# A change to a kernel

A Trainium2 kernel in raw Bass. Each change is traced through the code before it is run; then its result is given, and at the end why.

## The inputs

From the reference program:

~~~python
kernel_name = 'mk_adj_ffn_d1_adj_r2_b4e8ac'
~~~

The reference program's inputs, by name, type and shape:

~~~text
x: float32 [128, 64, 128]
adj: float32 [128, 64, 64]
L0_gnn_W_rel: float32 [128, 128]
L0_gnn_b_rel: float32 [128]
L0_gnn_W_root: float32 [128, 128]
L0_gnn_ln_gamma: float32 [128]
L0_gnn_ln_beta: float32 [128]
L0_ffn_Wg: float32 [8, 128]
L0_ffn_bg: float32 [8]
L0_ffn_W1: float32 [8, 512, 128]
L0_ffn_b1: float32 [8, 512]
L0_ffn_W2: float32 [8, 128, 512]
L0_ffn_b2: float32 [8, 128]
~~~

## The kernel

This version passes the check below.

~~~python
import concourse.bass as bass
import concourse.mybir as mybir
from contextlib import ExitStack
F32 = mybir.dt.float32
F16 = mybir.dt.float16
I32 = mybir.dt.int32
ACT = mybir.ActivationFunctionType
ALU = mybir.AluOpType
AXX = mybir.AxisListType.X
P = 128
E = 8
HID = 512
C = HID // P
TILES = 64
GT = 4
GW = GT * P
NQ = TILES // GT
GS = (8, 16, 16, 16, 8)
G = len(GS)
T0 = [sum(GS[:g]) for g in range(G + 1)]
Q0 = [t // GT for t in T0]
NS = [2 * s + E for s in GS]
S0 = [sum(NS[:g]) for g in range(G + 1)]
P0 = [s // 2 for s in S0]
NP = P0[G]
NC = NP // 2
TM, NSM = max(GS), max(NS)
BW = 2 * P
CW = 2 * BW
XR, YR = 4, 3
EPS = 1e-5
XS = 4.0
W1S = 32.0
W2S = 64.0
HS = XS * W1S
YS = HS * W2S
NEG = -3.0e38
K_ID, K_ONE, K_M, K_E, K_BREL, K_BG, K_DESC, K_FIRST, K_GAM, K_BET, K_END = (
    0, 128, 256, 384, 512, 640, 648, 656, 656 + NSM, 657 + NSM, 658 + NSM)
H_ID, H_NEG1, H_NEG2, H_TRI, H_ONE, H_B2M, H_END = 0, 128, 256, 384, 512, 640, 768
START = {6: 2, 7: 5, 8: 8, 9: 11, 10: 15, 11: 19, 12: 23, 13: 27, 14: 32, 15: 37}
STATS = {2: 0, 3: 9, 4: 27}
ROUTE = {1: 0, 2: 17, 3: 33, 4: 43}
COMBINE = {0: 24, 1: 26, 2: 60, 3: 62, 4: 64, 5: 66, 6: 78, 7: 80, 8: 82, 9: 83}
def turns(n, j, ring):
    return len(range(j, n, ring))
def group_of(n, starts):
    return max(g for g in range(G) if starts[g] <= n)
def build(nc, x, adj, wgn, w1, w2, b1, b2, kf, kh, out):
    ctx = ExitStack()
    with ctx:
        def sb(name, shape, dt=F32):
            return ctx.enter_context(nc.sbuf_tensor(name, shape, dt))
        def pb(name, dt=F32):
            return ctx.enter_context(nc.psum_tensor(name, [P, 512], dt))
        def sem(name):
            return ctx.enter_context(nc.semaphore(name))
        rows = [nc.dram_tensor(f"rows{b}", [P * NSM, P], F32, kind="Internal").ap() for b in range(2)]
        yrows = [nc.dram_tensor(f"yrows{g}", [P * NS[g], P], F32, kind="Internal").ap() for g in range(G)]
        rows_p = [rows[g % 2][0:P * NS[g], :].rearrange("(p b) d -> p (b d)", p=P) for g in range(G)]
        yrows_p = [r.rearrange("(p b) d -> p (b d)", p=P) for r in yrows]
        KF = sb("KF", [P, K_END])
        KH = sb("KH", [P, H_END], F16)
        WGN = sb("WGN", [P, 2 * P + E])
        WF = sb("WF", [P, 2 * P + E])
        AF = sb("AF", [P, P])
        X = sb("X", [P, TILES * P])
        ADJ = sb("ADJ", [P, 4 * GW])
        YG = [sb("YG0", [P, 2 * TM * P]), sb("YG1", [P, 2 * TM * P])]
        W1H = sb("W1H", [P, E * HID], F16)
        W1L = sb("W1L", [P, E * HID], F16)
        W2H = sb("W2H", [P, E * HID], F16)
        W2L = sb("W2L", [P, E * HID], F16)
        B2 = sb("B2", [P, E * P], F16)
        N4 = sb("N4", [P, 4 * GW])
        T4 = sb("T4", [P, 4 * GW])
        U4 = sb("U4", [P, 4 * GW])
        SCI, SHI = sb("SCI", [P, 2 * TILES]), sb("SHI", [P, 2 * TILES])
        SC1 = sb("SC1", [P, TILES])
        SCO, SHO = sb("SCO", [P, TILES]), sb("SHO", [P, TILES])
        STI, STO = sb("STI", [P, TM * 6]), sb("STO", [P, 2 * GT * 6])
        MEANI, MDIFI, VARI = sb("MEANI", [P, TM]), sb("MDIFI", [P, TM]), sb("VARI", [P, TM])
        MEANO, MDIFO, VARO = sb("MEANO", [P, 2 * GT]), sb("MDIFO", [P, 2 * GT]), sb("VARO", [P, 2 * GT])
        RAI, RTI = sb("RAI", [P, 2 * TM]), sb("RTI", [P, 2 * TM])
        RAO, RTO = sb("RAO", [P, 2 * GT]), sb("RTO", [P, 2 * GT])
        XHL = sb("XHL", [P, 2 * TM * 2 * P], F16)
        LG = sb("LG", [P, TILES * E])
        LG2 = sb("LG2", [P, TM * E])
        M1, M2, KM = sb("M1", [P, TM]), sb("M2", [P, TM]), sb("KM", [P, TM])
        EQ = sb("EQ", [P, TM * E])
        OH = sb("OH", [P, 2 * TM * E])
        DM, EX, DEN = sb("DM", [P, TM]), sb("EX", [P, TM]), sb("DEN", [P, TM])
        PR = sb("PR", [P, 2 * TILES])
        MK = sb("MK", [P, E * TM], F16)
        TOT, SC, POS = sb("TOT", [P, E * TM]), sb("SC", [P, E * TM]), sb("POS", [P, E * TM])
        CNT = sb("CNT", [P, E])
        CNI, PADI = sb("CNI", [P, E], I32), sb("PADI", [P, E], I32)
        PADF, PEND, SHF = sb("PADF", [P, E]), sb("PEND", [P, E]), sb("SHF", [P, E])
        SLF = sb("SLF", [P, 2 * TM])
        SLI, SLA, SLB = sb("SLI", [P, 2 * TM], I32), sb("SLA", [P, 2 * TM], I32), sb("SLB", [P, 2 * TM], I32)
        IDX = sb("IDX", [P, 2 * TILES], I32)
        BEF = sb("BEF", [1, NSM * (E - 1)])
        BES = sb("BES", [1, NSM])
        BEI = sb("BEI", [1, S0[G]], I32)
        XB = sb("XB", [P, XR * CW])
        YB = sb("YB", [P, YR * CW])
        XT = sb("XT", [P, 2 * 2 * BW], F16)
        HH = sb("HH", [P, 2 * C * BW], F16)
        HL = sb("HL", [P, 2 * C * BW], F16)
        B1R = XHL[:, :].bitcast(F32)
        B2F, BT = HL[:, :].bitcast(F32), HH[:, 0:E * P]
        ZW = NSM * P // 4
        ZERO = XB[:, 0:ZW]
        PH = [pb("PH0"), pb("PH1")]
        PX = pb("PX")
        PC = pb("PC")
        PY = [pb("PY0"), pb("PY1")]
        PA, PB = pb("PA"), pb("PB")
        WB = PX, *PY
        def banks(n):
            if n >= Q0[2]:
                return PA, PB, PC
            a, b = ((PA, PB), PH, (PA, PB), PH, (PA, PB), PY)[n]
            return a, b, b
        kf_in, wgn_in, kh_in = sem("kf_in"), sem("wgn_in"), sem("kh_in")
        x_in = [sem(f"x_in{g}") for g in range(G)]
        adj_zero, adj_in = sem("adj_zero"), [sem(f"adj_in{k}") for k in range(4)]
        w1_in, w2_in, b1_in, b2_in = sem("w1_in"), sem("w2_in"), sem("b1_in"), sem("b2_in")
        zero_made, zero_out = sem("zero_made"), [sem("zero_out0"), sem("zero_out1")]
        fold_made, fold_done, wf_made = sem("fold_made"), sem("fold_done"), sem("wf_made")
        w_done, whi_made, w_rest, wlo_made = sem("w_done"), sem("whi_made"), sem("w_rest"), sem("wlo_made")
        b2_zero, bt_made, b2_made = sem("b2_zero"), sem("bt_made"), sem("b2_made")
        dve_step, ones_made = sem("dve_step"), sem("ones_made")
        stats_made, sum_made = sem("stats_made"), sem("sum_made")
        h0_made, h0T_done, hT_made = sem("h0_made"), sem("h0T_done"), sem("hT_made")
        u_done, u_made, conv_done, conv_read = sem("u_done"), sem("u_made"), sem("conv_done"), sem("conv_read")
        scale_made, xn_made, xhi_made, xlo_made = sem("scale_made"), sem("xn_made"), sem("xhi_made"), sem("xlo_made")
        xnT_done, xnT_made, score_done, score_made = sem("xnT_done"), sem("xnT_made"), sem("score_done"), sem("score_made")
        gap_made, ex_made, mask_made, rank_done = sem("gap_made"), sem("ex_made"), sem("mask_made"), sem("rank_done")
        rank_used, slots_made, experts_made = sem("rank_used"), sem("slots_made"), sem("experts_made")
        scattered = [sem(f"scattered{g}") for g in range(G)]
        xb_in = [sem(f"xb_in{j}") for j in range(XR)]
        xT_done, xT_made = sem("xT_done"), sem("xT_made")
        ha_done, hb_done = sem("ha_done"), sem("hb_done")
        hia_made, hib_made, loa_made, lob_made = sem("hia_made"), sem("hib_made"), sem("loa_made"), sem("lob_made")
        y_done, y_made = sem("y_done"), sem("y_made")
        y_out = [sem(f"y_out{j}") for j in range(YR)]
        gathered = [sem(f"gathered{n}") for n in range(NQ)]
        combined, out_done = sem("combined"), sem("out_done")
        block = ctx.enter_context(nc.Block())
        def quad(t, n):
            return t[:, n % 4 * GW:(n % 4 + 1) * GW]
        def tile(t, k):
            return t[:, k * P:(k + 1) * P]
        def hi_lo(n):
            g = group_of(n, Q0)
            t = g % 2 * TM + (n - Q0[g]) * GT
            v = XHL[:, t * 2 * P:(t + GT) * 2 * P].rearrange("p (t s d) -> p s t d", s=2, d=P)
            return v[:, 0], v[:, 1]
        def chunk_cols(ch):
            g = group_of(2 * ch, P0)
            at = (2 * ch - P0[g]) * BW
            return g, slice(at, at + CW)
        @block.sync
        def _(sp):
            def load_adj(n):
                d = quad(ADJ, n).rearrange("p (t c) -> p t c", c=P)
                s = adj[:, n * GT * 64:(n + 1) * GT * 64].rearrange("p (t c) -> p t c", c=64)
                sp.dma_start(d[0:64, :, 0:64], s[0:64]).then_inc(adj_in[n % 4], 16)
                sp.dma_start(d[64:P, :, 64:P], s[64:P]).then_inc(adj_in[n % 4], 16)
            def load_x(g):
                a, b = T0[g] * P, T0[g + 1] * P
                sp.dma_start(X[:, a:b], x[:, a:b]).then_inc(x_in[g], 16)
            def load_rows(ch):
                g, c = chunk_cols(ch)
                if 2 * ch == P0[g]:
                    sp.wait_ge(scattered[g], 2 * GS[g] * 16)
                if ch >= XR:
                    sp.wait_ge(xT_done, 2 * (ch - XR) + 2)
                sp.dma_start(XB[:, ch % XR * CW:(ch % XR + 1) * CW], rows_p[g][:, c]).then_inc(xb_in[ch % XR], 16)
            def store_out(n):
                sp.wait_ge(combined, n + 1)
                sp.dma_start(out[:, n * GW:(n + 1) * GW], X[:, n * GW:(n + 1) * GW]).then_inc(out_done, 16)
            load_x(0)
            sp.dma_start(KF[:, :], kf[:, :]).then_inc(kf_in, 16)
            sp.dma_start(WGN[:, :], wgn[:, :]).then_inc(wgn_in, 16)
            sp.wait_ge(adj_zero, 1)
            load_adj(0)
            load_adj(1)
            load_x(1)
            sp.dma_start(KH[:, :], kh[:, :]).then_inc(kh_in, 16)
            load_adj(2)
            load_adj(3)
            for n in (4, 5):
                sp.wait_ge(conv_done, n - 3)
                load_adj(n)
            for b in range(2):
                sp.wait_ge(zero_out[b], 16)
            for ch in range(NC):
                load_rows(ch)
                for n, at in START.items():
                    if ch == at // 2 + 2:
                        sp.wait_ge(conv_done, n - 3)
                        load_adj(n)
                for n, at in COMBINE.items():
                    if ch == at // 2 + 6:
                        store_out(n)
            for n in range(NQ):
                if n not in COMBINE or COMBINE[n] // 2 + 6 >= NC:
                    store_out(n)
            sp.wait_ge(out_done, NQ * 16)
        @block.gpsimd
        def _(pool):
            nc.gpsimd.memset(ADJ[:, :], 0.0).then_inc(adj_zero, 1)
            nc.gpsimd.memset(ZERO, 0.0).then_inc(zero_made, 1)
            nc.gpsimd.memset(B2[:, :], 0.0).then_inc(b2_zero, 1)
            def scatter(g):
                pool.wait_ge(slots_made, g + 1)
                pool.wait_ge(xlo_made, Q0[g + 1])
                pool.wait_ge(xhi_made, Q0[g + 1])
                pool.wait_ge(zero_out[g % 2], 16)
                if g >= 2:
                    for j in range(XR):
                        pool.wait_ge(xb_in[j], 16 * turns(P0[g - 1] // 2, j, XR))
                for t in range(GS[g]):
                    for k in range(2):
                        col = 2 * T0[g] + k * GS[g] + t
                        src = (g % 2 * TM + t) * 2 * P
                        nc.gpsimd.indirect_dma_start(
                            rows[g % 2], bass.IndirectOffsetOnAxis(ap=IDX[:, col:col + 1], axis=0),
                            XHL[:, src:src + 2 * P].bitcast(F32), None).then_inc(scattered[g], 16)
            def gather(g):
                for j in range(YR):
                    pool.wait_ge(y_out[j], 16 * turns(P0[g + 1] // 2, j, YR))
                if g >= 2:
                    pool.wait_ge(combined, Q0[g - 1])
                for t in range(GS[g]):
                    for k in range(2):
                        col = 2 * T0[g] + k * GS[g] + t
                        dst = (t * 2 + k) * P
                        nc.gpsimd.indirect_dma_start(
                            YG[g % 2][:, dst:dst + P], None, yrows[g],
                            bass.IndirectOffsetOnAxis(ap=IDX[:, col:col + 1], axis=0)).then_inc(gathered[Q0[g] + t // GT], 16)
            scatter(0)
            scatter(1)
            gather(0)
            scatter(2)
            scatter(3)
            gather(1)
            scatter(4)
            gather(2)
            gather(3)
            gather(4)
            for n in range(NQ):
                pool.wait_ge(gathered[n], 2 * GT * 16)
        @block.vector
        def _(dve):
            steps = [0]
            def step(ins):
                ins.then_inc(dve_step, 1)
                steps[0] += 1
            def settle():
                dve.wait_ge(dve_step, steps[0])
            def once(ins):
                step(ins)
                settle()
            def guess(a, r, t):
                once(nc.vector.tensor_scalar(t.bitcast(I32), a.bitcast(I32), 1, None, ALU.logical_shift_right))
                once(nc.vector.tensor_scalar(r.bitcast(I32), t.bitcast(I32), -1.0, float(0x5F3759DF), ALU.mult, ALU.add))
            def newton(a, r, t):
                once(nc.vector.tensor_tensor(t, r, r, ALU.mult))
                once(nc.vector.scalar_tensor_tensor(t, t, -0.5, a, ALU.mult, ALU.mult))
                once(nc.vector.scalar_tensor_tensor(r, t, 1.5, r, ALU.add, ALU.mult))
            def moments(st, mean2, mdif, var):
                half = st.rearrange("p (k s) -> p s k", s=6)
                nc.vector.tensor_tensor(mean2, half[:, 1], half[:, 4], ALU.add)
                nc.vector.tensor_tensor(var, half[:, 2], half[:, 5], ALU.add)
                once(nc.vector.tensor_tensor(mdif, half[:, 1], half[:, 4], ALU.subtract))
                once(nc.vector.tensor_tensor(mdif, mdif, mdif, ALU.mult))
                once(nc.vector.scalar_tensor_tensor(var, mdif, P / 4.0, var, ALU.mult, ALU.add))
            def stats_in(g, i):
                if i == 0:
                    dve.wait_ge(x_in[g], 16)
                for k in range(GT * i, GT * i + GT):
                    step(nc.vector.bn_stats(STI[:, 6 * k:6 * k + 6], tile(X, T0[g] + k)))
            def scales_in_first(g):
                n = GS[g]
                settle()
                moments(STI[:, 0:6 * n], MEANI[:, 0:n], MDIFI[:, 0:n], VARI[:, 0:n])
                nc.vector.tensor_scalar(RAI[:, 0:n], VARI[:, 0:n], 1.0 / P, EPS, ALU.mult, ALU.add)
                once(nc.vector.tensor_scalar(RAI[:, n:2 * n], VARI[:, 0:n], (1.0 + EPS) / P, EPS * EPS, ALU.mult, ALU.add))
                a, r, t = RAI[:, 0:2 * n], SCI[:, 2 * T0[g]:2 * T0[g] + 2 * n], RTI[:, 0:2 * n]
                guess(a, r, t)
                newton(a, r, t)
            def scales_in_last(g):
                n, at = GS[g], 2 * T0[g]
                a, r, t = RAI[:, 0:2 * n], SCI[:, at:at + 2 * n], RTI[:, 0:2 * n]
                newton(a, r, t)
                newton(a, r, t)
                nc.vector.tensor_scalar(SC1[:, T0[g]:T0[g] + n], SCI[:, at:at + n], 1.0, None, ALU.add)
                for k in range(2):
                    ins = nc.vector.scalar_tensor_tensor(SHI[:, at + k * n:at + (k + 1) * n], MEANI[:, 0:n], -0.5,
                                                         SCI[:, at + k * n:at + (k + 1) * n], ALU.mult, ALU.mult)
                ins.then_inc(stats_made, 1)
                dve.wait_ge(stats_made, g + 1)
            def norm_in(n):
                g = group_of(n, Q0)
                if n >= 4:
                    dve.wait_ge(xnT_done, n - 3)
                    dve.wait_ge(xhi_made, n - 3)
                for k in range(GT):
                    t = n * GT + k
                    at = 2 * T0[g] + GS[g] + t - T0[g]
                    ins = nc.vector.tensor_scalar(quad(N4, n)[:, k * P:k * P + P - 1], X[:, t * P:t * P + P - 1],
                                                  SCI[:, at:at + 1], SHI[:, at:at + 1], ALU.mult, ALU.add)
                ins.then_inc(h0_made, 1)
            def residual(n):
                dve.wait_ge(conv_done, n + 1)
                dve.wait_ge(sum_made, n + 1)
                xv = X[:, n * GW:(n + 1) * GW]
                nc.vector.scalar_tensor_tensor(xv, banks(n)[0][:, :], 0.0, xv, ALU.max, ALU.add).then_inc(conv_read, 1)
                dve.wait_ge(conv_read, n + 1)
            def stats_out(n, i):
                for k in range(GT):
                    at = 6 * (GT * i + k)
                    step(nc.vector.bn_stats(STO[:, at:at + 6], tile(X, n * GT + k)))
            def scales_out_first(n, m):
                k = GT * m
                settle()
                moments(STO[:, 0:6 * k], MEANO[:, 0:k], MDIFO[:, 0:k], VARO[:, 0:k])
                once(nc.vector.tensor_scalar(RAO[:, 0:k], VARO[:, 0:k], 1.0 / P, EPS, ALU.mult, ALU.add))
                a, r, t = RAO[:, 0:k], SCO[:, n * GT:n * GT + k], RTO[:, 0:k]
                guess(a, r, t)
                newton(a, r, t)
            def scales_out_last(n, m):
                k = GT * m
                a, r, t = RAO[:, 0:k], SCO[:, n * GT:n * GT + k], RTO[:, 0:k]
                newton(a, r, t)
                newton(a, r, t)
                nc.vector.scalar_tensor_tensor(SHO[:, n * GT:n * GT + k], MEANO[:, 0:k], -0.5, r,
                                               ALU.mult, ALU.mult).then_inc(scale_made, m)
            def norm_out(n):
                dve.wait_ge(scale_made, n + 1)
                for k in range(GT):
                    t = n * GT + k
                    ins = nc.vector.tensor_scalar(quad(N4, n)[:, k * P:k * P + P - 1], X[:, t * P:t * P + P - 1],
                                                  SCO[:, t:t + 1], SHO[:, t:t + 1], ALU.mult, ALU.add)
                ins.then_inc(xn_made, 1)
            def split_low(n):
                dve.wait_ge(xhi_made, n + 1)
                hi, lo = hi_lo(n)
                nc.vector.scalar_tensor_tensor(lo, quad(N4, n).rearrange("p (t d) -> p t d", d=P), XS, hi,
                                               ALU.mult, ALU.subtract).then_inc(xlo_made, 1)
            def scores(n):
                dve.wait_ge(score_done, n + 1)
                src = banks(n)[0] if n < Q0[2] else PC
                nc.vector.tensor_copy(LG[:, n * GT * E:(n + 1) * GT * E], src[:, 0:GT * E]).then_inc(score_made, 1)
            def te(ap):
                return ap.rearrange("p (t e) -> p t e", e=E)
            def one_hot(m, src, top, oh):
                desc = KF[:, K_DESC:K_DESC + E].unsqueeze(1).to_broadcast([P, m, E])
                eq, km = te(EQ[:, 0:m * E]), KM[:, 0:m]
                once(nc.vector.tensor_reduce(top, te(src), AXX, ALU.max))
                once(nc.vector.tensor_tensor(eq, te(src), top.unsqueeze(2).to_broadcast([P, m, E]), ALU.is_equal))
                once(nc.vector.tensor_tensor(eq, eq, desc, ALU.mult))
                once(nc.vector.tensor_reduce(km, eq, AXX, ALU.max))
                once(nc.vector.tensor_tensor(te(oh), eq, km.unsqueeze(2).to_broadcast([P, m, E]), ALU.is_equal))
            def hots(m):
                return OH[:, 0:m * E], OH[:, TM * E:TM * E + m * E]
            def route_first(g):
                m = GS[g]
                dve.wait_ge(score_made, Q0[g + 1])
                one_hot(m, LG[:, T0[g] * E:T0[g + 1] * E], M1[:, 0:m], hots(m)[0])
            def route_second(g):
                m = GS[g]
                o1, o2 = hots(m)
                once(nc.vector.scalar_tensor_tensor(LG2[:, 0:m * E], o1, NEG, LG[:, T0[g] * E:T0[g + 1] * E], ALU.mult, ALU.add))
                one_hot(m, LG2[:, 0:m * E], M2[:, 0:m], o2)
                nc.vector.tensor_tensor(MK[:, 0:m * E].rearrange("p (e t) -> p t e", t=m), te(o1), te(o2),
                                        ALU.add).then_inc(mask_made, 1)
                nc.vector.tensor_tensor(DM[:, 0:m], M2[:, 0:m], M1[:, 0:m], ALU.subtract).then_inc(gap_made, 1)
            def route_slots(g):
                m = GS[g]
                tot, sc, pos = TOT[:, 0:m * E], SC[:, 0:m * E], POS[:, 0:m * E]
                def et(ap):
                    return ap.rearrange("p (e t) -> p e t", t=m)
                dve.wait_ge(rank_done, g + 1)
                once(nc.vector.tensor_copy(tot, PC[:, E * m:2 * E * m]))
                step(nc.vector.tensor_tensor_scan(sc, KF[:, K_ONE:K_ONE + E * m], tot, 0.0, ALU.mult, ALU.add))
                once(nc.vector.tensor_reduce(CNT[:, :], et(tot), AXX, ALU.add))
                step(nc.vector.tensor_tensor(pos, sc, tot, ALU.subtract))
                once(nc.vector.tensor_scalar(CNI[:, :], CNT[:, :], float(P - 1), None, ALU.add))
                step(nc.vector.tensor_tensor(pos, pos, PC[:, 0:E * m], ALU.add))
                once(nc.vector.tensor_scalar(PADI[:, :], CNI[:, :], 7, 7, ALU.logical_shift_right, ALU.logical_shift_left))
                once(nc.vector.tensor_copy(PADF[:, :], PADI[:, :]))
                once(nc.vector.tensor_tensor_scan(PEND[:, :], KF[:, K_ONE:K_ONE + E], PADF[:, :], 0.0, ALU.mult, ALU.add))
                once(nc.vector.tensor_tensor(SHF[:, :], PEND[:, :], PADF[:, :], ALU.subtract))
                once(nc.vector.tensor_tensor(SHF[:, :], SHF[:, :], CNT[:, :], ALU.add))
                once(nc.vector.tensor_tensor(SHF[:, :], SHF[:, :], et(sc)[:, :, m - 1], ALU.subtract))
                nc.vector.tensor_tensor(et(pos), et(pos), SHF[:, :].unsqueeze(2).to_broadcast([P, E, m]), ALU.add).then_inc(rank_used, 1)
                dve.wait_ge(rank_used, g + 1)
            def route_rows(g):
                m = GS[g]
                pos = POS[:, 0:m * E].rearrange("p (e t) -> p t e", t=m)
                eq, sli, sla, slb = te(EQ[:, 0:m * E]), SLI[:, 0:2 * m], SLA[:, 0:2 * m], SLB[:, 0:2 * m]
                for k in range(2):
                    once(nc.vector.tensor_tensor(eq, te(hots(m)[k]), pos, ALU.mult))
                    once(nc.vector.tensor_reduce(SLF[:, k * m:(k + 1) * m], eq, AXX, ALU.add))
                once(nc.vector.tensor_copy(sli, SLF[:, 0:2 * m]))
                step(nc.vector.tensor_scalar(sla, sli, P - 1, None, ALU.bitwise_and))
                once(nc.vector.tensor_scalar(slb, sli, 7, None, ALU.logical_shift_right))
                nc.vector.scalar_tensor_tensor(IDX[:, 2 * T0[g]:2 * T0[g + 1]], sla, float(NS[g]), slb,
                                               ALU.mult, ALU.add).then_inc(slots_made, 1)
            def route_blocks(g):
                m, b = GS[g], NS[g]
                bef = BEF[:, 0:b * (E - 1)].rearrange("p (b e) -> p b e", e=E - 1)
                once(nc.vector.tensor_tensor(bef, KF[0:1, K_FIRST:K_FIRST + b].unsqueeze(2).to_broadcast([1, b, E - 1]),
                                             PEND[0:1, 0:E - 1].unsqueeze(1).to_broadcast([1, b, E - 1]), ALU.is_ge))
                once(nc.vector.tensor_reduce(BES[:, 0:b], bef, AXX, ALU.add))
                nc.vector.tensor_scalar(BEI[:, S0[g]:S0[g + 1]], BES[:, 0:b], float(P), None, ALU.mult).then_inc(experts_made, 1)
                p1 = PR[:, 2 * T0[g]:2 * T0[g] + m]
                dve.wait_ge(ex_made, g + 1)
                once(nc.vector.tensor_scalar(DEN[:, 0:m], EX[:, 0:m], 1.0, None, ALU.add))
                once(nc.vector.reciprocal(p1, DEN[:, 0:m]))
                once(nc.vector.tensor_tensor(PR[:, 2 * T0[g] + m:2 * T0[g] + 2 * m], EX[:, 0:m], p1, ALU.mult))
            def low_half(p, h):
                dve.wait_ge((hia_made, hib_made)[h], p + 1)
                at = (p % 2 * 2 + h) * 2 * BW
                nc.vector.scalar_tensor_tensor(HL[:, at:at + 2 * BW], PH[h][:, :], 0.0, HH[:, at:at + 2 * BW],
                                               ALU.max, ALU.subtract).then_inc((loa_made, lob_made)[h], 1)
            def combine(n):
                g = group_of(n, Q0)
                dve.wait_ge(gathered[n], 2 * GT * 16)
                for e in range(2):
                    for k in range(GT):
                        t = n * GT + k
                        y = tile(YG[g % 2], (t - T0[g]) * 2 + e)
                        pr = 2 * T0[g] + e * GS[g] + t - T0[g]
                        ins = nc.vector.scalar_tensor_tensor(tile(X, t), y, PR[:, pr:pr + 1], tile(X, t), ALU.mult, ALU.add)
                        if e == 0:
                            step(ins)
                    if e == 0:
                        settle()
                ins.then_inc(combined, 1)
            nc.vector.memset(N4[:, :].rearrange("p (t d) -> p t d", d=P)[:, :, P - 1:P], 1.0).then_inc(ones_made, 1)
            dve.wait_ge(kf_in, 16)
            once(nc.vector.tensor_scalar(AF[:, :], KF[:, K_M:K_M + P], KF[:, K_GAM:K_GAM + 1], None, ALU.mult))
            nc.vector.tensor_copy(AF[:, P - 1:P], KF[:, K_BET:K_BET + 1]).then_inc(fold_made, 1)
            dve.wait_ge(ones_made, 1)
            for i in range(2):
                stats_in(0, i)
            scales_in_first(0)
            scales_in_last(0)
            norm_in(0)
            norm_in(1)
            for i in range(4):
                stats_in(1, i)
            scales_in_first(1)
            scales_in_last(1)
            norm_in(2)
            norm_in(3)
            def pair_of_quads(n):
                for i in range(2):
                    residual(n + i)
                    stats_out(n + i, i)
                scales_out_first(n, 2)
                scales_out_last(n, 2)
                norm_out(n)
                norm_out(n + 1)
            pair_of_quads(0)
            split_low(0)
            split_low(1)
            scores(0)
            scores(1)
            route_first(0)
            route_second(0)
            norm_in(4)
            norm_in(5)
            route_slots(0)
            route_rows(0)
            route_blocks(0)
            dve.wait_ge(bt_made, 1)
            nc.vector.scalar_tensor_tensor(B2[32:33, :], B2F[32:33, :], YS / 64.0, BT[32:33, :],
                                           ALU.mult, ALU.subtract).then_inc(b2_made, 1)
            pair_of_quads(2)
            split_low(2)
            split_low(3)
            scores(2)
            scores(3)
            pair_of_quads(4)
            split_low(4)
            split_low(5)
            scores(4)
            scores(5)
            for p in range(NP):
                for n, at in START.items():
                    if p == at + 5:
                        split_low(n)
                        scores(n)
                    if p == at + 2:
                        residual(n)
                    if p == at + 3:
                        scales_out_first(n, 1)
                    if p == at + 4:
                        scales_out_last(n, 1)
                low_half(p, 0)
                low_half(p, 1)
                for n, at in START.items():
                    if p == at + 2:
                        stats_out(n, 0)
                for g, at in STATS.items():
                    for i in range(GS[g] // GT):
                        if p == at + i // 2:
                            stats_in(g, i)
                    if p == at + 2:
                        scales_in_first(g)
                        scales_in_last(g)
                for g, at in ROUTE.items():
                    if p == at:
                        route_first(g)
                    if p == at + 1:
                        route_second(g)
                    if p == at + 2:
                        route_slots(g)
                        route_rows(g)
                    if p == at + 3:
                        route_blocks(g)
                for n, at in COMBINE.items():
                    if p == at:
                        combine(n)
            for n in range(NQ):
                if n not in COMBINE:
                    combine(n)
        @block.scalar
        def _(act):
            def h0_make(n):
                g = group_of(n, Q0)
                act.wait_ge(stats_made, g + 1)
                act.wait_ge(xnT_done, n - 3)
                act.wait_ge(xlo_made, n - 3)
                for k in range(GT):
                    t = n * GT + k
                    at = 2 * T0[g] + GS[g] + t - T0[g]
                    ins = nc.scalar.activation(quad(N4, n)[:, k * P:k * P + P - 1], X[:, t * P:t * P + P - 1], ACT.Identity,
                                               bias=SHI[:, at:at + 1], scale=SCI[:, at:at + 1])
                ins.then_inc(h0_made, 1)
            def plus_norm(n):
                g = group_of(n, Q0)
                act.wait_ge(stats_made, g + 1)
                act.wait_ge(h0_made, n + 1)
                for k in range(GT):
                    t = n * GT + k
                    at = 2 * T0[g] + t - T0[g]
                    ins = nc.scalar.activation(tile(X, t), tile(X, t), ACT.Identity, bias=SHI[:, at:at + 1], scale=SC1[:, t:t + 1])
                ins.then_inc(sum_made, 1)
            def norm_out(n):
                act.wait_ge(scale_made, n + 1)
                for k in range(GT):
                    t = n * GT + k
                    ins = nc.scalar.activation(quad(N4, n)[:, k * P:k * P + P - 1], X[:, t * P:t * P + P - 1], ACT.Identity,
                                               bias=SHO[:, t:t + 1], scale=SCO[:, t:t + 1])
                ins.then_inc(xn_made, 1)
            def hT_copy(n):
                act.wait_ge(h0T_done, n + 1)
                if n >= 4:
                    act.wait_ge(score_done, n - 3)
                nc.scalar.copy(quad(T4, n), banks(n)[0][:, :]).then_inc(hT_made, 1)
            def u_copy(n):
                act.wait_ge(u_done, n + 1)
                nc.scalar.copy(quad(U4, n), banks(n)[1][:, :]).then_inc(u_made, 1)
            def split_high(n):
                act.wait_ge(xn_made, n + 1)
                g = group_of(n, Q0)
                if g >= 2:
                    act.wait_ge(scattered[g - 2], 2 * GS[g - 2] * 16)
                nc.scalar.activation(hi_lo(n)[0], quad(N4, n).rearrange("p (t d) -> p t d", d=P), ACT.Copy,
                                     scale=XS).then_inc(xhi_made, 1)
            def xnT_copy(n):
                act.wait_ge(xnT_done, n + 1)
                nc.scalar.copy(quad(T4, n), banks(n)[2][:, :]).then_inc(xnT_made, 1)
            def exp_gap(g):
                act.wait_ge(gap_made, g + 1)
                nc.scalar.activation(EX[:, 0:GS[g]], DM[:, 0:GS[g]], ACT.Exp).then_inc(ex_made, 1)
            def weight_high(c):
                act.wait_ge(w_done, c + 1)
                hi, s = (W1H, W1S) if c < E else (W2H, W2S)
                nc.scalar.mul(hi[:, c % E * HID:(c % E + 1) * HID], WB[c % 3][:, :], s).then_inc(whi_made, 1)
            def weight_low(c):
                act.wait_ge(w_rest, c + 1)
                lo, s = (W1L, W1S) if c < E else (W2L, W2S)
                nc.scalar.mul(lo[:, c % E * HID:(c % E + 1) * HID], WB[c % 3][:, :], s).then_inc(wlo_made, 1)
            def split_weights(first):
                for c in range(first, first + E):
                    weight_high(c)
                    if c > first:
                        weight_low(c - 1)
                weight_low(first + E - 1)
            def xT_copy(p):
                act.wait_ge(xT_done, p + 1)
                if p >= 2:
                    act.wait_ge(hb_done, p - 1)
                nc.scalar.copy(XT[:, p % 2 * 2 * BW:(p % 2 + 1) * 2 * BW], PX[:, 0:BW].bitcast(F16)).then_inc(xT_made, 1)
            def high_half(p, h):
                act.wait_ge((ha_done, hb_done)[h], p + 1)
                if p >= 2:
                    act.wait_ge(y_done, p - 1)
                at = (p % 2 * 2 + h) * 2 * BW
                nc.scalar.activation(HH[:, at:at + 2 * BW], PH[h][:, :], ACT.Relu).then_inc((hia_made, hib_made)[h], 1)
            def y_copy(p):
                ch = p // 2
                act.wait_ge(y_done, p + 1)
                if p % 2 == 0 and ch >= YR:
                    act.wait_ge(y_out[ch % YR], 16 * (ch // YR))
                at = ch % YR * CW + p % 2 * BW
                nc.scalar.mul(YB[:, at:at + BW], PY[p % 2][:, 0:BW], 1.0 / YS).then_inc(y_made, 1)
            def store_y(ch):
                g, c = chunk_cols(ch)
                act.wait_ge(y_made, 2 * ch + 2)
                act.dma_start(yrows_p[g][:, c], YB[:, ch % YR * CW:(ch % YR + 1) * CW]).then_inc(y_out[ch % YR], 16)
            act.wait_ge(x_in[0], 16)
            act.dma_start(B1R[0:1, :], b1[:, :]).then_inc(b1_in, 16)
            act.dma_start(YG[0][:, :], w1[:, :]).then_inc(w1_in, 16)
            act.dma_start(YG[1][:, :], w2[:, :]).then_inc(w2_in, 16)
            for r in (0, 32):
                act.dma_start(B2F[r:r + 1, :], b2[:, :]).then_inc(b2_in, 16)
            act.wait_ge(fold_done, 1)
            nc.scalar.copy(WF[:, :], PA[:, 0:2 * P + E]).then_inc(wf_made, 1)
            act.wait_ge(zero_made, 1)
            for b in range(2):
                act.dma_start(rows[b].rearrange("(p n b) d -> p n (b d)", p=P, n=4),
                              ZERO.unsqueeze(1).to_broadcast([P, 4, ZW])).then_inc(zero_out[b], 16)
            for g in (2, 3, 4):
                a, b = T0[g] * P, T0[g + 1] * P
                act.dma_start(X[:, a:b], x[:, a:b]).then_inc(x_in[g], 16)
            for n in (0, 1):
                hT_copy(n)
            for n in (0, 1):
                u_copy(n)
            for n in (0, 1):
                plus_norm(n)
            split_weights(0)
            for n in (0, 1):
                split_high(n)
            for n in (0, 1):
                xnT_copy(n)
            act.wait_ge(b2_zero, 1)
            act.wait_ge(b2_in, 32)
            nc.scalar.activation(B2[0:1, :], B2F[0:1, :], ACT.Copy, scale=YS / 64.0).then_inc(b2_made, 1)
            nc.scalar.activation(BT[32:33, :], B2F[32:33, :], ACT.Copy, scale=YS / 64.0).then_inc(bt_made, 1)
            exp_gap(0)
            for n in (2, 3):
                hT_copy(n)
            for n in (2, 3):
                u_copy(n)
            for n in (2, 3):
                plus_norm(n)
            split_weights(E)
            for n in (2, 3):
                split_high(n)
            for n in (2, 3):
                xnT_copy(n)
            for n in (4, 5):
                hT_copy(n)
            for n in (4, 5):
                u_copy(n)
            for n in (4, 5):
                plus_norm(n)
            for n in (4, 5):
                split_high(n)
            for n in (4, 5):
                xnT_copy(n)
            act.wait_ge(b2_made, 2)
            xT_copy(0)
            for p in range(NP):
                if p + 1 < NP:
                    xT_copy(p + 1)
                high_half(p, 0)
                high_half(p, 1)
                if p >= 3 and p % 2 == 1:
                    store_y((p - 3) // 2)
                for n, at in START.items():
                    if p == at + 5:
                        xnT_copy(n)
                    if p == at + 1:
                        u_copy(n)
                    if p == at:
                        h0_make(n)
                if p:
                    y_copy(p - 1)
                for n, at in START.items():
                    if p == at + 5:
                        split_high(n)
                    if p == at + 4:
                        norm_out(n)
                    if p == at + 1:
                        plus_norm(n)
                    if p == at:
                        hT_copy(n)
                for g, at in ROUTE.items():
                    if p == at + 2:
                        exp_gap(g)
            y_copy(NP - 1)
            store_y(NC - 1)
        @block.tensor
        def _(pe):
            ident, ident16 = KF[:, K_ID:K_ID + P], KH[:, H_ID:H_ID + P]
            def h0_transpose(n):
                pe.wait_ge(h0_made, n + 1)
                for k in range(GT):
                    last = nc.tensor.transpose(tile(banks(n)[0], k), tile(quad(N4, n), k), ident)
                last.then_inc(h0T_done, 1)
            def relation(n):
                pe.wait_ge(hT_made, n + 1)
                for k in range(GT):
                    last = nc.tensor.matmul(tile(banks(n)[1], k), tile(quad(T4, n), k), WF[:, 0:P], start=True, stop=True)
                last.then_inc(u_done, 1)
            def convolve(n):
                pe.wait_ge(u_made, n + 1)
                pe.wait_ge(adj_in[n % 4], 32 * (n // 4 + 1))
                for k in range(GT):
                    o = tile(banks(n)[0], k)
                    nc.tensor.matmul(o, tile(quad(T4, n), k), WF[:, P:2 * P], start=True, stop=False)
                    last = nc.tensor.matmul(o, tile(quad(ADJ, n), k), tile(quad(U4, n), k), start=False, stop=True)
                last.then_inc(conv_done, 1)
            def xn_transpose(n):
                pe.wait_ge(xn_made, n + 1)
                for k in range(GT):
                    last = nc.tensor.transpose(tile(banks(n)[2], k), tile(quad(N4, n), k), ident)
                last.then_inc(xnT_done, 1)
            def score(n):
                pe.wait_ge(xnT_made, n + 1)
                bank = banks(n)[0] if n < Q0[2] else PC
                if n < Q0[2]:
                    pe.wait_ge(conv_read, n + 1)
                for k in range(GT):
                    last = nc.tensor.matmul(bank[:, k * E:(k + 1) * E], tile(quad(T4, n), k), WF[:, 2 * P:2 * P + E], start=True, stop=True)
                last.then_inc(score_done, 1)
            def rank(g):
                m = GS[g] * E
                pe.wait_ge(mask_made, g + 1)
                nc.tensor.matmul(PC[:, 0:m], KH[:, H_TRI:H_TRI + P], MK[:, 0:m], start=True, stop=True)
                nc.tensor.matmul(PC[:, m:2 * m], KH[:, H_ONE:H_ONE + P], MK[:, 0:m], start=True, stop=True).then_inc(rank_done, 1)
            def weight_whole(c):
                if c >= 3:
                    pe.wait_ge(wlo_made, c - 2)
                w = slice(c % E * HID, (c % E + 1) * HID)
                if c < E:
                    nc.tensor.matmul(WB[c % 3][:, :], KF[:, K_M:K_M + P], YG[0][:, w], start=True, stop=False)
                    nc.tensor.matmul(WB[c % 3][:, :], KF[0:1, K_E:K_E + P], B1R[0:1, w], start=False, stop=True).then_inc(w_done, 1)
                else:
                    nc.tensor.matmul(WB[c % 3][:, :], ident, YG[1][:, w], start=True, stop=True).then_inc(w_done, 1)
            def weight_rest(c):
                pe.wait_ge(whi_made, c + 1)
                hi, neg = (W1H, H_NEG1) if c < E else (W2H, H_NEG2)
                nc.tensor.matmul(WB[c % 3][:, :], KH[:, neg:neg + P], hi[:, c % E * HID:(c % E + 1) * HID],
                                 start=False, stop=True, skip_group_check=True).then_inc(w_rest, 1)
            def split_weights(first):
                for c in range(first, first + E):
                    weight_whole(c)
                    if c > first:
                        weight_rest(c - 1)
                weight_rest(first + E - 1)
            def rows_transpose(p):
                ch = p // 2
                if p % 2 == 0:
                    pe.wait_ge(xb_in[ch % XR], 16 * (ch // XR + 1))
                if p:
                    pe.wait_ge(xT_made, p)
                px = PX[:, 0:BW].bitcast(F16)
                for t in range(2):
                    at = ch % XR * CW + p % 2 * BW + t * P
                    src = XB[:, at:at + P].bitcast(F16)
                    for s in range(2):
                        last = nc.tensor.transpose(px[:, s * BW + t * P:s * BW + (t + 1) * P], src[:, s * P:(s + 1) * P], ident16)
                last.then_inc(xT_done, 1)
            def expert(b):
                return pe.value_load(BEI[0:1, b:b + 1], min_val=0, max_val=(E - 1) * P)
            def hidden(p, es):
                pe.wait_ge(xT_made, p + 1)
                at = p % 2 * 2 * BW
                for h in range(2):
                    if p:
                        pe.wait_ge((loa_made, lob_made)[h], p)
                    for t in range(2):
                        hi, lo = XT[:, at + t * P:at + (t + 1) * P], XT[:, at + BW + t * P:at + BW + (t + 1) * P]
                        for c in (2 * h, 2 * h + 1):
                            o = PH[h][:, c % 2 * BW + t * P:c % 2 * BW + (t + 1) * P]
                            wh = W1H[:, bass.ds(es[t] * C + c * P, P)]
                            wl = W1L[:, bass.ds(es[t] * C + c * P, P)]
                            nc.tensor.matmul(o, wh, hi, start=True, stop=False)
                            nc.tensor.matmul(o, wh, lo, start=False, stop=False)
                            last = nc.tensor.matmul(o, wl, hi, start=False, stop=True)
                    last.then_inc((ha_done, hb_done)[h], 1)
            def output(p, es):
                pe.wait_ge(loa_made, p + 1)
                pe.wait_ge(lob_made, p + 1)
                if p >= 2:
                    pe.wait_ge(y_made, p - 1)
                for t in range(2):
                    py = PY[p % 2][:, t * P:(t + 1) * P]
                    nc.tensor.matmul(py, KH[:, H_B2M:H_B2M + P], B2[:, bass.ds(es[t], P)], start=True, stop=False)
                    for c in range(C):
                        at = (p % 2 * C + c) * BW + t * P
                        wh = W2H[:, bass.ds(es[t] * C + c * P, P)]
                        wl = W2L[:, bass.ds(es[t] * C + c * P, P)]
                        nc.tensor.matmul(py, HH[:, at:at + P], wh, start=False, stop=False)
                        nc.tensor.matmul(py, HL[:, at:at + P], wh, start=False, stop=False)
                        last = nc.tensor.matmul(py, HH[:, at:at + P], wl, start=False, stop=c == C - 1)
                last.then_inc(y_done, 1)
            pe.wait_ge(kf_in, 16)
            pe.wait_ge(wgn_in, 16)
            pe.wait_ge(fold_made, 1)
            nc.tensor.matmul(PA[:, 0:P], AF[:, :], WGN[:, 0:P], start=True, stop=True)
            nc.tensor.matmul(PA[:, P:2 * P], AF[:, :], WGN[:, P:2 * P], start=True, stop=False)
            nc.tensor.matmul(PA[:, P:2 * P], KF[0:1, K_E:K_E + P], KF[0:1, K_BREL:K_BREL + P], start=False, stop=True)
            nc.tensor.matmul(PA[:, 2 * P:2 * P + E], KF[:, K_M:K_M + P], WGN[:, 2 * P:2 * P + E], start=True, stop=False)
            nc.tensor.matmul(PA[:, 2 * P:2 * P + E], KF[0:1, K_E:K_E + P], KF[0:1, K_BG:K_BG + E], start=False, stop=True).then_inc(fold_done, 1)
            pe.wait_ge(wf_made, 1)
            for n in (0, 1):
                h0_transpose(n)
            for n in (0, 1):
                relation(n)
            for n in (0, 1):
                convolve(n)
            pe.wait_ge(w1_in, 16)
            pe.wait_ge(b1_in, 16)
            pe.wait_ge(kh_in, 16)
            split_weights(0)
            for n in (0, 1):
                xn_transpose(n)
            for n in (0, 1):
                score(n)
            rank(0)
            for n in (2, 3):
                pe.wait_ge(score_made, n - 1)
                h0_transpose(n)
            for n in (2, 3):
                relation(n)
            for n in (2, 3):
                convolve(n)
            pe.wait_ge(w2_in, 16)
            split_weights(E)
            for n in (2, 3):
                xn_transpose(n)
            for n in (2, 3):
                score(n)
            pe.wait_ge(wlo_made, 2 * E)
            for n in (4, 5):
                pe.wait_ge(score_made, 3)
                h0_transpose(n)
            for n in (4, 5):
                relation(n)
            for n in (4, 5):
                convolve(n)
            for n in (4, 5):
                xn_transpose(n)
            for n in (4, 5):
                score(n)
            pe.wait_ge(b2_made, 2)
            pe.wait_ge(score_made, Q0[2])
            rows_transpose(0)
            before = None
            for p in range(NP):
                if p in P0:
                    pe.wait_ge(experts_made, P0.index(p) + 1)
                if p + 1 < NP:
                    rows_transpose(p + 1)
                es = [expert(2 * p), expert(2 * p + 1)]
                hidden(p, es)
                for n, at in START.items():
                    if p == at + 5:
                        pe.wait_ge(score_made, n)
                        pe.wait_ge(rank_used, group_of(n, Q0))
                        xn_transpose(n)
                    if p == at + 1:
                        pe.wait_ge(u_made, n)
                        relation(n)
                if p:
                    output(p - 1, before)
                before = es
                for n, at in START.items():
                    if p == at + 5:
                        score(n)
                    if p == at + 1:
                        convolve(n)
                    if p == at:
                        pe.wait_ge(conv_read, n)
                        pe.wait_ge(score_made, min(n, Q0[2]))
                        h0_transpose(n)
                for g, at in ROUTE.items():
                    if p == at + 1:
                        pe.wait_ge(score_made, Q0[g + 1])
                        rank(g)
            output(NP - 1, before)
def kernel(**inputs):
    import numpy as np
    import concourse.bacc as bacc
    from concourse.bass_utils import run_bass_kernel_spmd
    def c(a):
        return np.ascontiguousarray(a)
    a = {k: np.asarray(v) for k, v in inputs.items()}
    f32, f16 = np.float32, np.float16
    k = np.arange(P)
    m = np.eye(P, dtype=f32)
    m[P - 1] = -1
    m[:, P - 1] = 0
    e127 = np.zeros((P, P), f32)
    e127[:, P - 1] = 1
    kf = c(np.concatenate([
        np.eye(P, dtype=f32), np.ones((P, P), f32), m, e127,
        np.broadcast_to(a["L0_gnn_b_rel"], (P, P)),
        np.broadcast_to(a["L0_ffn_bg"], (P, E)),
        np.broadcast_to(np.arange(E, 0, -1, dtype=f32), (P, E)),
        np.broadcast_to(np.arange(NSM, dtype=f32) * P, (P, NSM)),
        a["L0_gnn_ln_gamma"][:, None], a["L0_gnn_ln_beta"][:, None]], axis=1))
    kf[:, K_M:K_M + P] = m
    b2m = np.zeros((P, P), f16)
    b2m[0] = b2m[32] = 64
    kh = c(np.concatenate([np.eye(P, dtype=f16), -np.eye(P, dtype=f16) / f16(W1S), -np.eye(P, dtype=f16) / f16(W2S),
                           (k[:, None] < k[None, :]).astype(f16), np.ones((P, P), f16),
                           b2m], axis=1))
    arrays = {
        "x": c(a["x"].reshape(TILES, P, P).transpose(1, 0, 2).reshape(P, TILES * P)),
        "adj": c(a["adj"].reshape(TILES, 2, 64, 64).transpose(1, 3, 0, 2).reshape(P, TILES * 64)),
        "wgn": c(np.concatenate([a["L0_gnn_W_rel"], a["L0_gnn_W_root"], a["L0_ffn_Wg"].T], axis=1)),
        "w1": c(a["L0_ffn_W1"].transpose(2, 0, 1).reshape(P, E * HID)),
        "w2": c(a["L0_ffn_W2"].reshape(E, P, C, P).transpose(3, 0, 2, 1).reshape(P, E * HID)),
        "b1": c(a["L0_ffn_b1"].reshape(1, E * HID)),
        "b2": c(a["L0_ffn_b2"].reshape(1, E * P)),
        "kf": kf, "kh": kh,
    }
    nc = bacc.Bacc("TRN2", target_bir_lowering=False, num_devices=1)
    aps = {n: nc.dram_tensor("in_" + n, v.shape, mybir.dt.from_np(v.dtype), kind="ExternalInput").ap()
           for n, v in arrays.items()}
    out = nc.dram_tensor("out", (P, TILES * P), F32, kind="ExternalOutput").ap()
    build(nc, **aps, out=out)
    r = run_bass_kernel_spmd(nc, [{"in_" + n: v for n, v in arrays.items()}], core_ids=[0])
    res = r.results[0]["out"]
    return np.ascontiguousarray(res.reshape(P, TILES, P).transpose(1, 0, 2).reshape(a["x"].shape))
~~~

## The check

Each version is built for the chip and then run in the instruction-level simulator with its race detector on. The run must end, and the outputs must be finite and agree with the reference within bounds. A version can fail by a data race, a semaphore race, a deadlock, NaN or inf, wrong values, a read of memory that it has not written, or a refusal by the build. The simulator fills memory that was never written with NaN and refuses most reads of bytes that still belong to an earlier tile.

## Change 1, to the kernel above

~~~diff
--- before.py
+++ after.py
@@ -102,6 +102,7 @@
         BEF = sb("BEF", [1, NSM * (E - 1)])
         BES = sb("BES", [1, NSM])
         BEI = sb("BEI", [1, S0[G]], I32)
+        IDLE = sb("IDLE", [P, 1])
         XB = sb("XB", [P, XR * CW])
         YB = sb("YB", [P, YR * CW])
         XT = sb("XT", [P, 2 * 2 * BW], F16)
@@ -181,19 +182,32 @@
             def store_out(n):
                 sp.wait_ge(combined, n + 1)
                 sp.dma_start(out[:, n * GW:(n + 1) * GW], X[:, n * GW:(n + 1) * GW]).then_inc(out_done, 16)
+            def zero_rows(b):
+                sp.wait_ge(zero_made, 1)
+                sp.dma_start(rows[b].rearrange("(p n b) d -> p n (b d)", p=P, n=4),
+                             ZERO.unsqueeze(1).to_broadcast([P, 4, ZW])).then_inc(zero_out[b], 16)
             load_x(0)
             sp.dma_start(KF[:, :], kf[:, :]).then_inc(kf_in, 16)
             sp.dma_start(WGN[:, :], wgn[:, :]).then_inc(wgn_in, 16)
             sp.wait_ge(adj_zero, 1)
             load_adj(0)
             load_adj(1)
+            sp.dma_start(B1R[0:1, :], b1[:, :]).then_inc(b1_in, 16)
             load_x(1)
             sp.dma_start(KH[:, :], kh[:, :]).then_inc(kh_in, 16)
+            sp.dma_start(YG[0][:, :], w1[:, :]).then_inc(w1_in, 16)
             load_adj(2)
             load_adj(3)
+            sp.dma_start(YG[1][:, :], w2[:, :]).then_inc(w2_in, 16)
+            for r in (0, 32):
+                sp.dma_start(B2F[r:r + 1, :], b2[:, :]).then_inc(b2_in, 16)
+            zero_rows(0)
             for n in (4, 5):
                 sp.wait_ge(conv_done, n - 3)
                 load_adj(n)
+            zero_rows(1)
+            for g in range(2, G):
+                load_x(g)
             for b in range(2):
                 sp.wait_ge(zero_out[b], 16)
             for ch in range(NC):
@@ -617,21 +631,10 @@
                 g, c = chunk_cols(ch)
                 act.wait_ge(y_made, 2 * ch + 2)
                 act.dma_start(yrows_p[g][:, c], YB[:, ch % YR * CW:(ch % YR + 1) * CW]).then_inc(y_out[ch % YR], 16)
-            act.wait_ge(x_in[0], 16)
-            act.dma_start(B1R[0:1, :], b1[:, :]).then_inc(b1_in, 16)
-            act.dma_start(YG[0][:, :], w1[:, :]).then_inc(w1_in, 16)
-            act.dma_start(YG[1][:, :], w2[:, :]).then_inc(w2_in, 16)
-            for r in (0, 32):
-                act.dma_start(B2F[r:r + 1, :], b2[:, :]).then_inc(b2_in, 16)
+            act.wait_ge(adj_zero, 1)
+            nc.scalar.activation(IDLE[:, :], ADJ[:, 0:1], ACT.Identity)
             act.wait_ge(fold_done, 1)
             nc.scalar.copy(WF[:, :], PA[:, 0:2 * P + E]).then_inc(wf_made, 1)
-            act.wait_ge(zero_made, 1)
-            for b in range(2):
-                act.dma_start(rows[b].rearrange("(p n b) d -> p n (b d)", p=P, n=4),
-                              ZERO.unsqueeze(1).to_broadcast([P, 4, ZW])).then_inc(zero_out[b], 16)
-            for g in (2, 3, 4):
-                a, b = T0[g] * P, T0[g + 1] * P
-                act.dma_start(X[:, a:b], x[:, a:b]).then_inc(x_in[g], 16)
             for n in (0, 1):
                 hT_copy(n)
             for n in (0, 1):
~~~

### Trace

1. The hunks, in order.
- Hunk 1: new SBUF tensor `IDLE`, [128, 1] fp32.
- Hunk 2: the sync queue gains `zero_rows(b)` (waits `zero_made`, reads `ZERO`, writes `rows[b]`, increments `zero_out[b]`). It also takes over the loads of `B1R` (`b1_in`), `YG[0]` (`w1_in`), `YG[1]` (`w2_in`), `B2F` rows 0 and 32 (`b2_in`), and `load_x(2..4)` (`x_in[g]`).
- Hunk 3: the scalar queue loses `act.wait_ge(x_in[0], 16)`, those DMAs, `act.wait_ge(zero_made, 1)`, the two zeroing DMAs and three X loads. It gains `act.wait_ge(adj_zero, 1)` and an Identity activation that reads `ADJ[:, 0:1]` and writes `IDLE`.

2. `IDLE` costs 4 bytes per partition, so no space sum is needed. Only the new activation writes it and nothing reads it. SBUF in and SBUF out, fp32, is legal for the scalar engine, and `h0_make` uses `ACT.Identity` too. The bias and scale arguments are omitted here; the builder's defaults are not among the printed lines.

3. The new read: `nc.scalar.activation(IDLE[:, :], ADJ[:, 0:1], ACT.Identity)`. It covers column 0 of `ADJ` on partitions 0..127. Were those bytes written first? `nc.gpsimd.memset(ADJ[:, :], 0.0).then_inc(adj_zero, 1)` writes them all, and `act.wait_ge(adj_zero, 1)` precedes the read. The read of unwritten memory is closed by that wait.

4. Who else writes column 0 of `ADJ`? In `load_adj(0)`, `quad(ADJ, 0)` is `ADJ[:, 0:512]`, rearranged to `d[p, t, c]` with t = 0..3 and c = 0..127.
- The first DMA writes `d[0:64, :, 0:64]`. For t = 0 that is partitions 0..63, columns 0..63, which includes column 0.
- The second writes `d[64:P, :, 64:P]`, columns 64..127 for t = 0, which misses column 0.

So partitions 0..63 of column 0, 4 bytes each, are both read by the activation and written by the first DMA of `load_adj(0)`.

5. Is that pair ordered? The sync queue runs `sp.wait_ge(adj_zero, 1)` and then `load_adj(0)`. The scalar queue runs `act.wait_ge(adj_zero, 1)` and then the activation. Both are released by the same increment of `adj_zero`.
- Read after the DMA would need a scalar wait from which the DMA's completion follows, such as one on `adj_in[0]`. Before the activation the scalar queue waits on `adj_zero` alone; only `convolve` on the tensor engine waits on `adj_in[n % 4]`.
- DMA after the read would need a sync wait from which the activation's completion follows, such as one on something that the activation, or a later scalar compute instruction, increments, directly or through other engines. The activation carries no `then_inc`, and before `load_adj(0)` the sync queue waits on `adj_zero` alone.

The Trainium skill, page "Trainium Architecture — The Big Picture", states that engines run in parallel, synchronize only through semaphores, and that unsynchronized access to the same memory is a real hazard. A DMA write and a scalar read of the same SBUF bytes have no edge in either direction, on any schedule. That the value in `IDLE` is never used does not order the accesses. This is a data race, among the first instructions of the run.

6. Neighbours of the activation on the scalar engine. The next instruction is the copy of `PA` into `WF`, behind `fold_done`; it shares no bytes with `IDLE` or `ADJ`. The later overwrite by `load_adj(4)`, also slot 0, waits `conv_done` ≥ 1. That follows `u_made` from `u_copy(0)`, a later scalar instruction, so only `load_adj(0)` is exposed.

7. Waits removed with the block.
- `act.wait_ge(x_in[0], 16)`: does `plus_norm(0)` still see X group 0? It waits `stats_made` ≥ 1, and the vector engine reaches that only after `dve.wait_ge(x_in[g], 16)` in `stats_in(0, 0)`. The order survives through that chain.
- `act.wait_ge(zero_made, 1)` reappears as `sp.wait_ge(zero_made, 1)` in `zero_rows`, ahead of each read of `ZERO`.

8. The moved loads and their readers. `B1R` (bytes of `XHL`) and `YG[0]` are read by `weight_whole(0..7)` after `pe.wait_ge(w1_in, 16)` and `pe.wait_ge(b1_in, 16)`. `YG[1]` is read after `pe.wait_ge(w2_in, 16)`. `B2F` is read after `act.wait_ge(b2_in, 32)`, two DMAs of 16 each, so only the full count passes; the vector read follows `bt_made`. Each semaphore receives the same total as before: 16, 16, 16, 32. All are plain fp32 copies, legal on the sync queue. None of these destinations has an earlier writer to race with.

9. Can the later position of `zero_rows(1)` and `load_x(2..4)` close a cycle? They now sit behind `conv_done` ≥ 1 (n = 4) and ≥ 2 (n = 5).
- `convolve(0)` needs `u_made` ≥ 1 and `adj_in[0]` ≥ 32; `convolve(1)` needs `u_made` ≥ 2 and `adj_in[1]` ≥ 32.
- Upstream are, among others, `x_in[0]`, `kf_in`, `wgn_in`, `fold_made`, `fold_done`, `wf_made`, `h0_made`, `hT_made`. All come from DMAs issued before the wait or from engines that need nothing later on the sync queue.
- `norm_in(0)` and `norm_in(1)` precede `stats_in(1, ·)`, and `load_x(1)` is issued before the wait as well.

The sync queue therefore passes both waits. `zero_out[1]` is first needed by `scatter(1)`, and `x_in[2]` by `stats_in(2, 0)` at p = 0, both issued without further waits. No deadlock arises.

10. `ZERO` is `XB[:, 0:1280]` (NSM = 40, 40·128/4). `load_rows(0)` overwrites `XB[:, 0:512]`. The loop `sp.wait_ge(zero_out[b], 16)` for b = 0, 1 stays ahead of it, so both zeroing DMAs have finished reading. The Trainium skill, page "DMA: Bandwidth & Descriptors", says only the full completion count shows that a DMA has landed, and 16 is the full count here. `scatter(0)` and `scatter(1)` wait `zero_out[g % 2]` ≥ 16 before writing `rows`.

11. X loads: `T0` = 0, 8, 24, 40, 56, 64. Groups 2, 3, 4 fill columns 3072..5119, 5120..7167, 7168..8191, identical to the removed scalar loads and disjoint from groups 0 and 1. Each first reader is `stats_in(g, 0)` behind `x_in[g]` ≥ 16, and `h0_make` follows `stats_made`.

12. Weighing. The moved DMAs keep their semaphores, counts and guarding waits, and the new order on the sync queue forms no cycle. One fault stands: the activation's read of `ADJ[0:64, 0:1]` against the write by the first DMA of `load_adj(0)`, unordered on every schedule and met at the start of the run. The outputs would not change, but the race detector should report this pair first. The forecast is a data race in SBUF.

Verdict before the run: it fails with a data race (chance of passing: 6 in 100).

### Result

The version failed with a data race.

~~~text
RaceCondition: Single-core race (core 0)
READ(ADJ) without proper synchronization with prior op WRITE(ADJ) that updates adj_in0 to 16, but this READ only waited on adj_in0 >= 0. The prior op is SDMA packets on HWDGE queue of SP (qSPDynamicHW) engines 0,1,2,3,4,5,6,7,8,9,10,11,12,13,14,15 (#3 on engine 0).
Prior Instruction I-56 :  SP DMACopy wait:S[adj_zero]>=1 out=[dt.float32@ADJ_set:[[2048, 64], [128, 4], [1, 64]]] in=[dt.float32@in_adj_set:[[4096, 64], [64, 4], [1, 64]]] queue=qSPDynamicHW mode=Copy oob_is_err=True cce_op=AluOpType.bypass single_packet=False ant_dge_precooked=False  update:S[adj_in0]+=16
Current Instruction I-2908 : ACT Activation wait:S[adj_zero]>=1 out=[dt.float32@IDLE_set:[[1, 128], [1, 1]]] in=[dt.float32@ADJ_set:[[2048, 128], [1, 1]], 0, 1, 0] func=ActivationFunctionType.Identity 
~~~

## Trying a fix

Steps 4 and 5 found it: I-2908, the `IDLE` activation, and I-56, the first DMA of `load_adj(0)`, share only `adj_zero` ≥ 1, hence `adj_in0` ≥ 0. The repair needs initialized input without later writers; `N4[:, P - 1:P]` behind `ones_made` qualifies without delaying either queue's DMA.

~~~diff
--- before.py
+++ after.py
@@ -632,6 +632,6 @@
                 act.wait_ge(y_made, 2 * ch + 2)
                 act.dma_start(yrows_p[g][:, c], YB[:, ch % YR * CW:(ch % YR + 1) * CW]).then_inc(y_out[ch % YR], 16)
-            act.wait_ge(adj_zero, 1)
-            nc.scalar.activation(IDLE[:, :], ADJ[:, 0:1], ACT.Identity)
+            act.wait_ge(ones_made, 1)
+            nc.scalar.activation(IDLE[:, :], N4[:, P - 1:P], ACT.Identity)
             act.wait_ge(fold_done, 1)
             nc.scalar.copy(WF[:, :], PA[:, 0:2 * P + E]).then_inc(wf_made, 1)
~~~

The vector memset fills column 127 of `N4` on all 128 partitions and raises `ones_made` to 1 before any vector wait. Every later `N4` write stops at column 126 of its tile, so the activation has one ordered writer and no later one. No count or space changes. The remaining risk is a fault hidden behind this early race, in the moved loads, but their semaphores and readers hold. A pass is expected. Chance of passing: 90 in 100.

The patched version passed the check.

The pass confirms that the race is gone and that the moved DMAs hold in the simulator with the patched read; the patched version was not run on a chip. The patch cures the fault: the activation now reads bytes with one writer, and `ones_made` orders that write first. It adds no wait to the sync queue and keeps the early activation and every moved load. No second place needs mending. The try's "needs initialized input without later writers" was too strict: input with later writers would also serve if semaphores ordered each of them after the read.

## Why change 1 failed

The deciding rule comes from the Trainium skill, page "Trainium Architecture — The Big Picture": engines synchronize only through semaphores. Before the change the only reader of `ADJ` was `convolve`, behind `pe.wait_ge(adj_in[n % 4], 32 * (n // 4 + 1))`.

By the code only the checker objects: nothing reads `IDLE`, so either value leaves the outputs unchanged on a chip (not run).

The trace in hindsight. Steps 4 and 5 decided it and hold.

Step 9 has a false statement: "`zero_out[1]` is first needed by `scatter(1)`". The sync queue's own `sp.wait_ge(zero_out[b], 16)` needs it earlier, before `load_rows(0)`; `scatter(1)` waits for `slots_made` ≥ 2, reached at p = 2. Its "both issued without further waits" also passes over the `sp.wait_ge(zero_made, 1)` in `zero_rows(1)`, a count that `zero_rows(0)` has already waited for. The finding of no deadlock is unaffected.

Step 2 left the omitted bias and scale to unprinted defaults. The message shows the instruction built with operands `0, 1, 0`.

To carry over. When a change adds an instruction, even one whose result is unused, list every writer of the bytes it reads, DMAs included, and find what orders each write before or after the read. A wait on the memset's semaphore does not order the read against a DMA that the same increment releases.
